# A change to a kernel

A Trainium2 kernel in Tile for eight cores. Each change is traced through the code before it is run; then its result is given, and at the end why.

## The inputs

From the reference program:

~~~python
kernel_name = 'mk_macaron_d2_jaxref_r8_5182d2'
~~~

The reference program's inputs, by name, type and shape, before any split over the cores:

~~~text
L0_attn_hidden_states: bfloat16 [2, 1024, 256]
L0_attn_Wq: bfloat16 [256, 256]
L0_attn_Wk: bfloat16 [256, 256]
L0_attn_Wv: bfloat16 [256, 256]
L0_attn_Wo: bfloat16 [256, 256]
L0_ffn_proj1: bfloat16 [1024, 256]
L0_ffn_proj1_bias: bfloat16 [1024]
L0_ffn_proj2: bfloat16 [256, 1024]
L0_ffn_proj2_bias: bfloat16 [256]
L0_ffn_gate_w: bfloat16 [256, 8]
L1_attn_Wq: bfloat16 [2048, 256]
L1_attn_Wk: bfloat16 [512, 256]
L1_attn_Wv: bfloat16 [512, 256]
L1_attn_Wo: bfloat16 [256, 2048]
L1_attn_bo: bfloat16 [256]
L1_ffn_W1: bfloat16 [6, 1024, 256]
L1_ffn_B1: bfloat16 [6, 1024]
L1_ffn_W2: bfloat16 [6, 256, 1024]
L1_ffn_B2: bfloat16 [6, 256]
L1_ffn_LN_G: bfloat16 [5, 256]
L1_ffn_LN_B: bfloat16 [5, 256]
~~~

## The kernel

This version passes the check below.

~~~python
import numpy as np
import ml_dtypes
from contextlib import ExitStack
from concourse import mybir, bass
from concourse.masks import make_identity
dt = mybir.dt
AF = mybir.ActivationFunctionType
ALU = mybir.AluOpType
AX = mybir.AxisListType
BF = dt.bfloat16
F32 = dt.float32
EPS = 1e-5
BETA = 0.5
LO, HI = 1e-20, 1e20
def input_shard_spec():
    return {}
def _tables():
    t = np.arange(8)[:, None] + 8 * np.arange(128)[None, :]
    p = np.arange(128)
    inv = 1.0 / (10000.0 ** (np.arange(0, 16, 2, dtype=np.float64) / 16.0))
    ang = t[:, None, :] * inv[p % 8][None, :, None]
    sgn = np.where(p % 16 < 8, -1.0, 1.0)[None, :, None]
    cs = np.concatenate([np.cos(ang), np.sin(ang) * sgn], axis=2).astype(np.float32)
    R, r = p // 16, p % 16
    q = np.arange(16)
    c = np.arange(8)
    m = (8 * r + R)[None, :, None] <= (8 * q[None, None, :] + c[:, None, None])
    neg = np.zeros((8, 128, 128), np.float32)
    for g in range(4):
        neg[:, 32 * g:32 * g + 16, :] = np.where(m, 0.0, -1e30).transpose(0, 2, 1)
    eye = np.tile((p[:, None] % 32 == q[None, :]).astype(np.float32), (8, 1, 4))
    hm = np.concatenate([p[:, None] // 16 == c[None, :], (p[:, None] // 16) % 2 == np.arange(2)[None, :]],
                        axis=1).astype(np.float32)
    key = (128 * np.arange(8)[:, None, None] + 8 * np.arange(16)[None, None, :]
           + np.arange(8)[None, :, None]).reshape(-1)
    full = (key[None, None, :] <= t[:, :, None]).astype(ml_dtypes.bfloat16)
    f32 = np.concatenate([cs, np.tile(hm, (8, 1, 1))], axis=2)
    keep = np.repeat(m.astype(np.float32), 4, axis=2)
    b16 = np.concatenate([neg, eye, keep], axis=2).astype(ml_dtypes.bfloat16)
    tab = np.concatenate([f32, np.ascontiguousarray(b16).view(np.float32)], axis=2)
    return np.ascontiguousarray(tab), full
def kernel(tc, ins, outs):
    nc = tc.nc
    out = outs[0]
    V, S, G, T = nc.vector, nc.scalar, nc.gpsimd, nc.tensor
    tab_np, full_np = _tables()
    tab_d = nc.inline_tensor(tab_np, name="tables")
    full_d = nc.inline_tensor(full_np, name="full_mask")
    GRP = [list(range(8))]
    with tc.sbuf_pool(name="const", bufs=1) as cp, \
            tc.sbuf_pool(name="work", bufs=2) as wp, \
            tc.psum_pool(name="psum", bufs=1) as pp, \
            tc.manual_schedule(engines={mybir.EngineType.Pool, mybir.EngineType.PE, mybir.EngineType.SP,
                                        mybir.EngineType.Activation, mybir.EngineType.DVE}):
        ab = {"es": ExitStack()}
        def banks(nm):
            ab["es"].close()
            ab["es"] = ExitStack()
            ab["pool"] = ab["es"].enter_context(tc.psum_pool(name=nm, bufs=1))
        def A(shape):
            return ab["pool"].tile(shape, F32, name="A", tag="A", bufs=4)
        def A2():
            return ab["pool"].tile([128, 2, 512], F32, name="AA", tag="AA", bufs=2)
        banks("psA0")
        def Y(shape, dtype=F32):
            if "spare" in ab:
                return A(shape)
            return pp.tile(shape, dtype, name="Y", tag="Y", bufs=2)
        def TP(shape, dtype=BF):
            return pp.tile(shape, dtype, name="T", tag="T", bufs=2)
        def W(shape, dtype, tag, bufs=2):
            return wp.tile(shape, dtype, name=tag, tag=tag, bufs=bufs)
        es0 = ExitStack()
        ap0 = es0.enter_context(tc.sbuf_pool(name="a0", bufs=1))
        pida = nc.scalar.partition_id()
        def wT(src, kt, cols, nm, pool=cp, eng=None):
            t_ = pool.tile([128, kt, cols], BF, name=nm)
            (eng or nc.sync).dma_start_transpose(out=t_[:], in_=src[:, :])
            return t_
        vecg = ap0.tile([20, 128], BF, name="vecg")
        nc.sync.dma_start(out=vecg[0:10], in_=ins["L1_ffn_LN_G"].rearrange("n (a p) -> (n a) p", p=128))
        nc.sync.dma_start(out=vecg[10:20], in_=ins["L1_ffn_LN_B"].rearrange("n (a p) -> (n a) p", p=128))
        b2p = cp.tile([128, 256], BF, name="b2p")
        nc.sync.dma_start(out=b2p[:], in_=ins["L0_ffn_proj2_bias"][:].partition_broadcast(128))
        xb = ap0.tile([128, 2, 256], BF, name="xb")
        Xv = ins["L0_attn_hidden_states"].rearrange("b (p j) d -> j p b d", j=8)
        nc.scalar.dma_start(out=xb[:], in_=Xv[bass.ds(pida, 1)].rearrange("j p b d -> (j p) b d"))
        wz = ap0.tile([128, 512], BF, name="wz")
        V.memset(wz[:], 0.0)
        p1r = cp.tile([128, 1024], BF, name="p1r")
        V.memset(p1r[:], 0.0)
        nc.scalar.dma_start(out=p1r[0:1, :], in_=ins["L0_ffn_proj1_bias"].rearrange("(a p) -> a p", a=1))
        tab = cp.tile([128, 394], F32, name="tab")
        nc.scalar.dma_start(out=tab[:], in_=tab_d[bass.ds(pida, 1)].rearrange("j p f -> (j p) f"))
        cs = tab[:, 0:256].rearrange("p (a f) -> p a f", a=2)
        hm = tab[:, 256:266]
        mneg = tab[:, 266:330].bitcast(BF)
        eye = tab[:, 330:362].bitcast(BF).rearrange("p (h q) -> p h q", q=16)
        keep = tab[:, 362:394].bitcast(BF)
        def table(func):
            S.preload_act_table(func)
        table(AF.Gelu)
        p1T = wT(ins["L0_ffn_proj1"], 2, 1024, "p1T")
        p2T = wT(ins["L0_ffn_proj2"], 8, 256, "p2T")
        b1r = ap0.tile([128, 1024], BF, name="b1r")
        V.memset(b1r[:], 0.0)
        nc.sync.dma_start(out=b1r[0:6, :], in_=ins["L1_ffn_B1"][:, :])
        wkT = wT(ins["L0_attn_Wk"], 2, 256, "wkT", ap0)
        wvT = wT(ins["L0_attn_Wv"], 2, 256, "wvT", ap0)
        wqT = wT(ins["L0_attn_Wq"], 2, 256, "wqT", ap0)
        W1T = [wT(ins["L1_ffn_W1"][i], 2, 1024, f"W1T{i}") for i in range(2)]
        idn = cp.tile([128, 128], BF, name="idn")
        make_identity(nc, idn[:])
        nhalf = cp.tile([128, 1], F32, name="nhalf")
        G.memset(nhalf[:], -0.5)
        ones = cp.tile([128, 1], F32, name="ones")
        G.memset(ones[:], 1.0)
        stl = [cp.tile([128, 9], F32, name=f"st{k}") for k in range(4)]
        for k in range(4):
            V.memset(stl[k][:, 6:8], 0.0)
            V.memset(stl[k][:, 8:9], 256.0 * EPS)
        def warm(n, lhsT=None):
            for _ in range(n):
                T.matmul(out=A([128, 512])[:], lhsT=wz[:, 0:128] if lhsT is None else lhsT, rhs=wz[:],
                         start=True, stop=True)
        warm(13)
        onr = cp.tile([128, 128], BF, name="onr")
        V.memset(onr[:], 1.0)
        cnt = [0]
        x0 = [xb[:, 0, :], xb[:, 1, :]]
        xt = [[cp.tile([128, 256], F32, name=f"x{k}_{b}")[:] for b in range(2)] for k in range(3)]
        nh1 = [cp.tile([128, 256], BF, name=f"nh1_{b}") for b in range(2)]
        nb1 = [cp.tile([128, 256], BF, name=f"nb1_{b}") for b in range(2)]
        nbs = cp.tile([128, 256], BF, name="nbs")
        h1t = cp.tile([128, 8, 128], BF, name="h1t")
        def ln_stat(src, to=None):
            st = stl[cnt[0] % 4]
            cnt[0] += 1
            mv, rs = to or (W([128, 2], F32, "mv", 4), W([128, 1], F32, "rs", 4))
            V.bn_stats(out=st[:, 0:6], in_=src)
            V.bn_aggr(out=mv[:], in_=st[:])
            G.tensor_tensor(out=rs[:], in0=mv[:, 1:2], in1=nhalf[:], op=ALU.pow)
            return mv, rs
        def ln_norm(src, mv, rs, nh=None):
            if nh is None:
                nh = W([128, 256], BF, "nh", 4)
            V.tensor_scalar(out=nh[:], in0=src, scalar1=mv[:, 0:1], scalar2=rs[:],
                            op0=ALU.subtract, op1=ALU.mult)
            return nh
        def ln_hat(src, nh=None):
            return ln_norm(src, *ln_stat(src), nh)
        def to_T(nh, dst):
            evac(trans(nh), dst, None)
        def evac(tp, dst=None, off=BETA):
            if dst is None:
                dst = W([128, 2, 128], BF, "nT")[:]
            if off is None:
                V.tensor_copy(out=dst, in_=tp[:])
            else:
                V.tensor_scalar(out=dst, in0=tp[:], scalar1=off, scalar2=None, op0=ALU.add)
            return dst
        def trans(nh):
            tp = TP([128, 2, 128])
            for k in range(2):
                T.transpose(out=tp[:, k, :], in_=nh[:, k * 128:(k + 1) * 128], identity=idn[:])
            return tp
        def mm1(nT, w1, brow=None, hT=None, hook=None):
            if hT is None:
                hT = W([128, 8, 128], BF, "hT", 3)
            for half in range(2):
                ps = A([128, 4, 128])
                for j in range(4):
                    hc = half * 4 + j
                    hs = slice(hc * 128, (hc + 1) * 128)
                    for k in range(2):
                        T.matmul(out=ps[:, j, :], lhsT=w1[:, k, hs], rhs=nT[:, k, :],
                                 start=k == 0, stop=k == 1 and brow is None)
                    if brow is not None:
                        T.matmul(out=ps[:, j, :], lhsT=brow[:, hs], rhs=onr[:], start=False, stop=True)
                if half == 0 and hook is not None:
                    hook()
                for j in range(0, 4, 2):
                    S.activation(out=hT[:, 4 * half + j:4 * half + j + 2, :], in_=ps[:, j:j + 2, :], func=AF.Gelu)
            return hT
        def mm2a(hT, w2, nb, y=None):
            y = Y([128, 256]) if y is None else y
            T.matmul(out=y[:], lhsT=idn[:], rhs=nb, start=True, stop=False)
            for hc in range(4):
                T.matmul(out=y[:], lhsT=hT[:, hc, :], rhs=w2[:, hc, :], start=False, stop=False)
            return y
        def mm2b(y, hT, w2):
            for hc in range(4, 8):
                T.matmul(out=y[:], lhsT=hT[:, hc, :], rhs=w2[:, hc, :], start=False, stop=hc == 7)
        st_ = [{}, {}]
        GAP = []
        def ready(t):
            d = st_[t]
            d["nT"] = evac(trans(d["nh"]), None, d["off"])
            if d.get("nbl") is not None:
                d.pop("nbl")()
        def half_step(t, w1, w2, post, other=None):
            d = st_[t]
            hT = mm1(d["nT"], w1, p1r if w1 is p1T else None)
            y = mm2a(hT, w2, d["nb"])
            if other is not None:
                other()
            mm2b(y, hT, w2)
            post(t, y)
        def post_mid(i, nh_out=None, nb_out=None):
            def f(t, y, st=None):
                d = st_[t]
                mv, rs = st or ln_stat(y[:])
                yc = W([128, 256], BF, "yc")
                V.tensor_scalar(out=yc[:], in0=y[:], scalar1=mv[:, 0:1], scalar2=None, op0=ALU.subtract)
                nh = W([128, 256], BF, "nh", 4) if nh_out is None else nh_out[t]
                V.tensor_scalar(out=nh[:], in0=yc[:], scalar1=rs[:], scalar2=None, op0=ALU.mult)
                nb = W([128, 256], BF, "nb", 4) if nb_out is None else nb_out[t]
                V.tensor_tensor(out=nb[:], in0=nh[:], in1=G_b[:, i, :], op=ALU.mult)
                if GAP:
                    GAP.pop(0)()
                d.update(nh=nh, nb=nb[:], off=BETA)
                add = lambda: G.tensor_tensor(out=nb[:], in0=nb[:], in1=LB1[:, i, :], op=ALU.add)
                if nb_out is None:
                    d["nbl"] = add
                else:
                    add()
            return f
        def start1(t, src, nh_out=None, nb_out=None, st=None):
            d = st_[t]
            nh = ln_norm(src, *(st or ln_stat(src)), nh_out)
            nb = W([128, 256], BF, "nb", 4) if nb_out is None else nb_out
            V.tensor_tensor(out=nb[:], in0=nh[:], in1=B2_0[:], op=ALU.add)
            d.update(nh=nh, nb=nb[:], off=BETA)
        def resid(dst, src):
            def f(t, y):
                V.scalar_tensor_tensor(out=dst[t], in0=y[:], scalar=0.5, in1=src[t], op0=ALU.mult, op1=ALU.add)
            return f
        def then(f, g):
            def h(t, y):
                f(t, y)
                g(t)
            return h
        def start0(t, src):
            d = st_[t]
            d.update(nh=ln_hat(src), nb=b2p[:], off=None)
        def flag_sum(sums, n):
            ok = W([128, n], F32, "ok", 1)
            V.tensor_scalar(out=ok[:], in0=sums, scalar1=LO, scalar2=None, op0=ALU.is_gt)
            V.scalar_tensor_tensor(out=ok[:], in0=sums, scalar=HI, in1=ok[:], op0=ALU.is_lt, op1=ALU.mult)
            okr = W([128, 1], F32, "okr", 1)
            V.tensor_reduce(out=okr[:], in_=ok[:], axis=AX.X, op=ALU.add)
            return okr
        def flag_reduce(okr):
            f = TP([1, 1], F32)
            T.matmul(out=f[:], lhsT=okr[:], rhs=ones[:], start=True, stop=True)
            fi = W([1, 1], dt.int32, "fi", 1)
            V.tensor_copy(out=fi[:], in_=f[:])
            return fi
        def load_flag(fi, n):
            _, (v,) = nc.values_load_multi_w_load_instructions(
                fi[:], min_val=0, max_val=n * 128, skip_runtime_bounds_check_because="a count of n*128 flags")
            return v
        def safe_head(fp, scale, nd):
            sm, p, pt, qf, kf, vf = (fp[k] for k in ("sm", "p", "pt", "qf", "kf", "vf"))
            for half in range(2):
                ps = A([128, 512])
                sl = slice(half * 512, half * 512 + 512)
                T.matmul(out=ps[:], lhsT=qf, rhs=kf[:, sl], start=True, stop=True)
                V.tensor_tensor(out=sm[:, sl], in0=ps[:], in1=m01[:, sl], op=ALU.mult)
            V.tensor_tensor(out=sm, in0=sm, in1=fp["mneg"], op=ALU.add)
            mx = W([128, 1], F32, "mx", 1)
            V.tensor_reduce(out=mx[:], in_=sm, axis=AX.X, op=ALU.max)
            V.tensor_scalar(out=sm, in0=sm, scalar1=mx[:], scalar2=None, op0=ALU.subtract)
            S.activation(out=p, in_=sm, func=AF.Exp, scale=scale)
            for half in range(2):
                tp = TP([128, 4, 128])
                for j in range(4):
                    T.transpose(out=tp[:, j, :], in_=p[:, (half * 4 + j) * 128:(half * 4 + j + 1) * 128],
                                identity=idn[:])
                V.tensor_copy(out=pt[:, half * 4:half * 4 + 4, :], in_=tp[:])
            c = Y([128, nd + 1])
            for kb in range(8):
                T.matmul(out=c[:], lhsT=pt[:, kb, :], rhs=vf[:, kb, :], start=kb == 0, stop=kb == 7)
            rc = W([128, 1], F32, "rcf", 1)
            V.reciprocal(out=rc[:], in_=c[:, nd:nd + 1])
            return c, rc
        def scratch(t0, t1, t2, t3, nd):
            fp = {"sm": t0.bitcast(F32), "kf": t1[:, 0:1024], "mneg": t1[:, 1024:2048],
                  "p": t2[:, 0:1024], "pt": t2[:, 1024:2048].rearrange("p (k f) -> p k f", f=128),
                  "qf": t3[:, 0:128], "cf": t3[:, 128:256],
                  "vf": t3[:, 256:256 + 8 * (nd + 1)].rearrange("p (k f) -> p k f", k=8)}
            V.tensor_scalar(out=fp["mneg"], in0=m01[:], scalar1=1.0, scalar2=3e38,
                            op0=ALU.subtract, op1=ALU.mult)
            return fp
        ap = ap0
        KG = ap.tile([128, 2, 8, 2, 128], BF, name="KG")
        VG = ap.tile([128, 2, 8, 272], BF, name="VG")
        P0 = [ap.tile([128, 16, 128], BF, name=f"P0_{k}") for k in range(8)]
        va = [ap.tile([128, 16, 17], BF, name=f"va{b}") for b in range(2)]
        kT = [ap.tile([128, 2, 128], BF, name=f"kT{b}") for b in range(2)]
        nTa = [ap.tile([128, 2, 128], BF, name=f"nTa{b}") for b in range(2)]
        qe = ap.tile([128, 2, 2, 2, 128], BF, name="qe")
        KB = ap.tile([128, 2, 2, 8, 8, 16], BF, name="KB")
        sums0 = ap.tile([128, 2, 16], F32, name="sums0")
        ctx0 = ap.tile([128, 2, 256], BF, name="ctx0")
        wkR = ap.tile([128, 2, 256], BF, name="wkR")
        wqR = ap.tile([128, 2, 256], BF, name="wqR")
        for b in range(2):
            G.memset(va[b][:, :, 16:17], 1.0)
        for kb in range(1, 6):
            G.memset(P0[kb][:, :, 0:16 * kb], 0.0)
        xa = xt[0]
        def rot(dst, src, f=G.tensor_copy):
            d4 = dst[:].rearrange("p k (h t e) -> p (k h) t e", t=2, e=8)
            s4 = src[:].rearrange("p k (h t e) -> p (k h) t e", t=2, e=8)
            for tw in range(2):
                f(out=d4[:, :, tw, :], in_=s4[:, :, 1 - tw, :])
        gT = cp.tile([128, 2, 6], F32, name="gT")
        lT = cp.tile([128, 2, 6], F32, name="lT")
        Lm = ap0.tile([128, 12, 128], BF, name="Lm")
        sel = ap0.tile([128, 6, 128], BF, name="sel")
        def prep_vec():
            gps = TP([128, 20])
            T.transpose(out=gps[:], in_=vecg[:], identity=idn[:20, :20])
            V.memset(gT[:, :, 0:1], 1.0)
            V.memset(lT[:, :, 0:1], -1.0 / 256.0)
            for k in range(2):
                V.tensor_copy(out=gT[:, k, 1:6], in_=gps[:, k:10:2])
                V.scalar_tensor_tensor(out=lT[:, k, 1:6], in0=gps[:, 10 + k:20:2], scalar=1.0 / BETA,
                                       in1=gT[:, k, 1:6], op0=ALU.mult, op1=ALU.subtract)
            V.tensor_scalar(out=lT[:, :, 1:6], in0=lT[:, :, 1:6], scalar1=1.0 / 256.0, scalar2=None, op0=ALU.mult)
        AS = [ap0.tile([128, 2, 512], BF, name=f"AS{i}") for i in range(2)]
        def prep_pe(i, half, alloc):
            sl = slice(half * 512, half * 512 + 512)
            aps = alloc()
            for k in range(2):
                T.matmul(out=aps[:], lhsT=Lm[:, 6 * k + i, :], rhs=W1T[i][:, k, sl], start=k == 0, stop=False)
                yield None
            T.matmul(out=aps[:], lhsT=sel[:, i, :], rhs=b1r[:, sl], start=False, stop=True)
            yield aps
        def prep_dv(i, half, src):
            sl = slice(half * 512, half * 512 + 512)
            for k in range(2):
                V.scalar_tensor_tensor(out=W1T[i][:, k, sl], in0=W1T[i][:, k, sl], scalar=gT[:, k, i:i + 1],
                                       in1=src, op0=ALU.mult, op1=ALU.add)
        def prep_act(i, half, dst):
            for aps in prep_pe(i, half, lambda: A([128, 512])):
                pass
            S.copy(out=dst, in_=aps[:])
        def prep_all():
            for i in range(2, 5):
                for half in range(2):
                    for aps in prep_pe(i, half, lambda: TP([128, 512], F32)):
                        if aps is not None:
                            prep_dv(i, half, aps[:])
                        yield
        PIECES = prep_all()
        def pieces(n):
            for _ in range(n):
                next(PIECES, None)
        cosb = cs[:, 0, :].unsqueeze(1).to_broadcast([128, 2, 128])
        sinb = cs[:, 1, :].unsqueeze(1).to_broadcast([128, 2, 128])
        def rope_mm(w, wr, nT, ps):
            for i, ww in enumerate((w, wr)):
                for d in range(2):
                    for k in range(2):
                        T.matmul(out=ps[:, i * 2 + d, :], lhsT=ww[:, k, d * 128:(d + 1) * 128],
                                 rhs=nT[:, k, :], start=k == 0, stop=k == 1)
        def rope_dve(ps, dst):
            rope_add(rope_mul(ps), dst)
        def rope_add(t, dst):
            V.tensor_tensor(out=dst, in0=t[0][:], in1=t[1][:], op=ALU.add)
        def rope_mul(ps):
            t1 = W([128, 2, 128], F32, "rt1")
            t2 = W([128, 2, 128], F32, "rt2")
            V.tensor_tensor(out=t1[:], in0=ps[:, 0:2, :], in1=cosb, op=ALU.mult)
            V.tensor_tensor(out=t2[:], in0=ps[:, 2:4, :], in1=sinb, op=ALU.mult)
            return t1, t2
        start0(0, x0[0])
        ready(0)
        warm(2)
        start0(1, x0[1])
        h0 = mm1(st_[0]["nT"], p1T, p1r)
        prep_vec()
        rot(wkR, wkT)
        y0 = mm2a(h0, p2T, b2p[:])
        ready(1)
        mm2b(y0, h0, p2T)
        resid(xa, x0)(0, y0)
        ln = ln_stat(xa[0])
        V.tensor_scalar(out=sel[:], in0=idn[:, 0:6].unsqueeze(2).to_broadcast([128, 6, 128]),
                        scalar1=1.0 / (256.0 * BETA), scalar2=None, op0=ALU.mult)
        st_[0].update(nh=ln_norm(xa[0], *ln))
        h1 = mm1(st_[1]["nT"], p1T, p1r)
        rot(wqR, wqT, S.copy)
        table(AF.Exp)
        to_T(st_[0]["nh"], nTa[0][:])
        V.tensor_copy(out=Lm[:], in_=lT[:].rearrange("p k n -> p (k n)").unsqueeze(2).to_broadcast([128, 12, 128]))
        y1 = mm2a(h1, p2T, b2p[:])
        mm2b(y1, h1, p2T)
        V.scalar_tensor_tensor(out=xa[1], in0=y1[:], scalar=0.5, in1=x0[1], op0=ALU.mult, op1=ALU.add)
        lnx = ln_stat(xa[1])
        with tc.collective(replica_groups=GRP, shared_outs=[KG[:], VG[:]], sems=4) as cc:
            incs = []
            def send0(b):
                incs.append(cc.remote_dma_broadcast_einops(
                    KG[:, b], kT[b][:], remote_sem=cc.sems[2 * b], repeat="R p b f -> S p R b f"))
                n = 0
                for a in range(8):
                    n += cc.remote_dma_broadcast_einops(
                        VG[:, b, a, :], va[b][16 * a:16 * a + 16].rearrange("p h e -> p (h e)"),
                        remote_sem=cc.sems[2 * b + 1], repeat="R r f -> S (R r) f")
                incs.append(n)
            def kv0(b):
                ps = A([128, 4, 128])
                rope_mm(wkT, wkR, nTa[b], ps)
                pv = A([128, 256])[:]
                for k in range(2):
                    T.matmul(out=pv, lhsT=nTa[b][:, k, :], rhs=wvT[:, k, :], start=k == 0, stop=k == 1)
                S.copy(out=va[b][:, :, 0:16], in_=pv.rearrange("p (h e) -> p h e", e=16))
                rope_dve(ps, kT[b][:])
            def q0m(b):
                ps = A([128, 4, 128])
                rope_mm(wqT, wqR, nTa[b], ps)
                return ps
            def q0v(b, t):
                q_ = W([128, 2, 128], BF, "q")
                rope_add(t, q_[:])
                for v_ in range(2):
                    V.tensor_scalar(out=qe[:, b, :, v_, :], in0=q_[:], scalar1=hm[:, 8 + v_:9 + v_], scalar2=None,
                                    op0=ALU.mult)
            kv0(0)
            send0(0)
            qp = q0m(0)
            prep_act(0, 0, AS[0][:, 0, :])
            to_T(ln_norm(xa[1], *lnx), nTa[1][:])
            q0v(0, rope_mul(qp))
            kv0(1)
            send0(1)
            prep_act(0, 1, AS[0][:, 1, :])
            qt1 = rope_mul(q0m(1))
            for half in range(2):
                prep_act(1, half, AS[1][:, half, :])
            warm(2)
            for kb in range(6, 8):
                G.memset(P0[kb][:, :, 0:16 * kb], 0.0)
            for b in range(2):
                cc.wait_inc(cc.sems[2 * b], incs[2 * b], acquire=[KG[:, b]])
                cc.wait_inc(cc.sems[2 * b + 1], incs[2 * b + 1], acquire=[VG[:, b]])
        m01 = cp.tile([128, 1024], BF, name="m01")
        pids = nc.sync.partition_id()
        W2T = []
        for i in range(2, 6):
            W1T.append(wT(ins["L1_ffn_W1"][i], 2, 1024, f"W1T{i}"))
        woT = wT(ins["L0_attn_Wo"], 2, 256, "woT", ap0)
        B2_b = ap0.tile([128, 6, 256], BF, name="B2_b")
        nc.sync.dma_start(out=B2_b[:], in_=ins["L1_ffn_B2"][:, :].partition_broadcast(128))
        G_b = cp.tile([128, 5, 256], BF, name="G_b")
        nc.sync.dma_start(out=G_b[:], in_=ins["L1_ffn_LN_G"][:, :].partition_broadcast(128))
        LB1 = cp.tile([128, 5, 256], BF, name="LB1")
        nc.sync.dma_start(out=LB1[:], in_=ins["L1_ffn_LN_B"][:, :].partition_broadcast(128))
        for i in range(6):
            W2T.append(wT(ins["L1_ffn_W2"][i], 8, 256, f"W2T{i}"))
        wk1 = wT(ins["L1_attn_Wk"], 2, 512, "wk1")
        wv1 = wT(ins["L1_attn_Wv"], 2, 512, "wv1")
        wq1 = wT(ins["L1_attn_Wq"], 2, 2048, "wq1")
        wo1 = wT(ins["L1_attn_Wo"], 16, 256, "wo1")
        nc.sync.dma_start(out=m01[:], in_=full_d[bass.ds(pids, 1)].rearrange("j p f -> (j p) f"))
        bo_b = cp.tile([128, 256], BF, name="bo_b")
        nc.sync.dma_start(out=bo_b[:], in_=ins["L1_attn_bo"][:].partition_broadcast(128))
        B2_0 = cp.tile([128, 256], BF, name="B2_0")
        xc, xd = xt[1], xt[2]
        def wo0(b, cT=None):
            if cT is None:
                cT = evac(trans(ctx0[:, b]), None, None)
            y = Y([128, 256])
            for k in range(2):
                T.matmul(out=y[:], lhsT=cT[:, k, :], rhs=woT[:, k, :], start=k == 0, stop=k == 1)
            V.tensor_tensor(out=xc[b], in0=y[:], in1=xa[b], op=ALU.add)
        SEQ = [(b, kbs) for b in range(2) for kbs in ((0,), (1,), (2,), (3,), (4, 5), (6, 7))]
        NS = len(SEQ)
        AT = {}
        def kb_copy(b):
            for d in range(2):
                V.tensor_copy(out=KB[:, b, d].rearrange("p k R r -> p R k r"),
                              in_=KG[:, b, :, d, :].rearrange("p R (k r) -> p R k r", r=16))
        def qk(s_, i):
            b, kbs = SEQ[s_]
            pa = AT[s_, i] = A2()
            off = 0
            for kb in kbs:
                n = 128 - 16 * kb
                for d in range(2):
                    for gi in range(2):
                        rows = slice(64 * i + 32 * gi, 64 * i + 32 * gi + 32)
                        T.matmul(out=pa[:, gi, off + 2 * d * n:off + 2 * d * n + 2 * n],
                                 lhsT=KB[rows, b, d, kb].rearrange("p R r -> p (R r)"),
                                 rhs=qe[rows, b, d, :, 16 * kb:128], start=d == 0 and off == 0, stop=False,
                                 skip_group_check=True)
                for gi in range(2):
                    rows = slice(64 * i + 32 * gi, 64 * i + 32 * gi + 32)
                    o_ = pa[:, gi, off:off + 4 * n].rearrange("p (h q) -> p h q", q=n)[:, :, 0:16]
                    T.matmul(out=o_, lhsT=mneg[rows, :], rhs=eye[rows], start=False, stop=True,
                             skip_group_check=True)
                off += 4 * n
            off = 0
            for kb in kbs:
                n = 128 - 16 * kb
                S.activation(out=P0[kb][:, 8 * i:8 * i + 8, 16 * kb:128].rearrange("p (g h) q -> p g h q", g=2),
                             in_=pa[:, :, off:off + 4 * n].rearrange("p g (h q) -> p g h q", q=n),
                             func=AF.Exp, scale=0.25)
                off += 4 * n
        def pv(s_, i):
            b, kbs = SEQ[s_]
            if kbs[0] == 0 and i == 0:
                if b == 1:
                    AT[b] = Y([128, 512])
                AT["C"] = AT[b]
            C = AT[b]
            for kb in kbs:
                for hp in range(8 * i, 8 * i + 8):
                    h = hp % 4 // 2 * 8 + hp // 4 * 2 + hp % 2
                    T.matmul(out=C[:, 17 * h:17 * h + 17], lhsT=P0[kb][:, hp, :],
                             rhs=VG[:, b, kb, 17 * h:17 * h + 17],
                             start=(kb == 0 and hp == 0), stop=(kb == 7 and hp == 15), skip_group_check=True)
        def fill(n):
            for _ in range(n):
                T.matmul(out=AT["C"][:, 272:512], lhsT=wz[:, 0:128], rhs=wz[:, 0:240], start=False, stop=False,
                         skip_group_check=True)
        def ctx_out(b):
            Cv = AT[b][:, 0:272].rearrange("p (h e) -> p h e", e=17)
            rc = sums0[:, b, :]
            V.reciprocal(out=rc, in_=Cv[:, :, 16])
            V.tensor_tensor(out=ctx0[:, b].rearrange("p (h e) -> p h e", e=16), in0=Cv[:, :, 0:16],
                            in1=rc.unsqueeze(2).to_broadcast([128, 16, 16]), op=ALU.mult)
        fin0 = then(resid(xd, xc), lambda t: start1(t, xd[t], nh1[t], nb1[t]))
        def front0(hook, mid, post, y0=None, ln=None):
            h0 = mm1(st_[0]["nT"], p1T, p1r, None, hook)
            mid()
            y0 = mm2a(h0, p2T, b2p[:], y0)
            mm2b(y0, h0, p2T)
            post()
            resid(xd, xc)(0, y0)
            ln = ln_stat(xd[0], ln)
            mm1(st_[1]["nT"], p1T, p1r, h1t)
            return y0, ln
        def tail0a():
            AT["c"] = evac(trans(ctx0[:, 0]), None, None)
        def tail0b():
            wo0(0, AT["c"])
            AT["ln"] = ln_stat(xc[0])
        def tail0c():
            st_[0].update(nh=ln_norm(xc[0], *AT["ln"]), nb=b2p[:], off=None)
        EXTRA = {(1, 1): lambda: kb_copy(1), (5, 1): lambda: ctx_out(0), (8, 0): tail0a, (9, 0): tail0b,
                 (9, 1): tail0c, (10, 1): lambda: ready(0)}
        NPC = (0, 0, 0, 2, 0, 2, 2, 1, 1, 1, 0, 0)
        NFL = (2, 2, 1, 0, 1, 0, 0, 1, 1, 1, 1, 0)
        for e in (T, V, S):
            e.addr_align(256, max_nops=0)
        kb_copy(0)
        q0v(1, qt1)
        banks("psB")
        qk(0, 0)
        qk(0, 1)
        AT[0] = AT["C"] = Y([128, 512])
        T.matmul(out=AT["C"][:, 272:512], lhsT=wz[:, 0:128], rhs=wz[:, 0:240], start=True, stop=False,
                 skip_group_check=True)
        fill(10)
        for i in range(2):
            for half in range(2):
                prep_dv(i, half, AS[i][:, half, :])
        for s_ in range(NS):
            if s_ + 1 < NS:
                qk(s_ + 1, 0)
                qk(s_ + 1, 1)
            for i in range(2):
                pv(s_, i)
                if (s_, i) == (5, 1):
                    fill(NFL[s_])
                if (s_, i) in EXTRA:
                    EXTRA[s_, i]()
                pieces(NPC[s_])
                if (s_, i) != (5, 1):
                    fill(NFL[s_])
        G.tensor_copy(out=B2_0[:], in_=B2_b[:, 0, :])
        G.tensor_tensor(out=LB1[:], in0=LB1[:], in1=B2_b[:, 1:6, :], op=ALU.add)
        banks("psA1")
        table(AF.Gelu)
        ctx_out(1)
        def tail1a():
            AT["c"] = evac(trans(ctx0[:, 1]), None, None)
        def tail1b():
            wo0(1, AT["c"])
            ln = ln_stat(xc[1])
            AT["ok"] = flag_sum(sums0[:].rearrange("p b h -> p (b h)"), 32)
            st_[1].update(nh=ln_norm(xc[1], *ln), nb=b2p[:], off=None)
        A5 = cp.tile([128, 2, 512], BF, name="A5")
        def tail1c():
            for half in range(2):
                prep_act(5, half, A5[:, half, :])
            ready(1)
            AT["fi"] = flag_reduce(AT["ok"])
        y0, ln0 = front0(tail1a, tail1b, tail1c)
        fi = AT["fi"]
        v = load_flag(fi, 32)
        with tc.If(v != 32 * 128, preferred_fallthrough_block=False):
            ab["spare"] = True
            fp = scratch(*[P0[k][:].rearrange("p h q -> p (h q)") for k in range(4)], 16)
            with tc.For_i(0, 2) as lb:
                with tc.For_i(0, 2) as ld:
                    V.tensor_copy(out=fp["kf"], in_=KB[:, bass.ds(lb, 1), bass.ds(ld, 1)]
                                  .rearrange("p b d k R r -> p (b d k R r)"))
                    with tc.For_i(0, 8) as lh:
                        qv = [qe[:, bass.ds(lb, 1), bass.ds(ld, 1), v_, :].rearrange("p b d q -> p (b d q)")
                              for v_ in range(2)]
                        V.tensor_tensor(out=fp["qf"], in0=qv[0], in1=qv[1], op=ALU.add)
                        V.tensor_tensor(out=fp["qf"], in0=fp["qf"],
                                        in1=hm[:, bass.ds(lh, 1)].to_broadcast([128, 128]), op=ALU.mult)
                        V.tensor_copy(out=fp["vf"], in_=VG[:, bass.ds(lb, 1), :, bass.ds((ld * 8 + lh) * 17, 17)]
                                      .rearrange("p b k e -> p (b k) e"))
                        c, rcf = safe_head(fp, 0.25, 16)
                        V.tensor_scalar(out=ctx0[:, bass.ds(lb, 1), bass.ds((ld * 8 + lh) * 16, 16)]
                                        .rearrange("p b e -> p (b e)"), in0=c[:, 0:16],
                                        scalar1=rcf[:], scalar2=None, op0=ALU.mult)
            for b in range(2):
                wo0(b)
            start0(0, xc[0])
            ready(0)
            front0(None, lambda: start0(1, xc[1]), lambda: ready(1), y0, ln0)
            del ab["spare"]
        start1(0, xd[0], nh1[0], nb1[0], ln0)
        es0.close()
        xe, xf = xt[0], xt[1]
        ap = cp
        es1 = ExitStack()
        ap = es1.enter_context(tc.sbuf_pool(name="a1", bufs=1))
        KG = ap.tile([128, 2, 8, 4, 128], BF, name="K1G")
        VG = ap.tile([128, 2, 8, 516], BF, name="V1G")
        RO, RS = [], []
        o = 0
        for kb in range(8):
            RO.append(o)
            RS.append(4 * (128 - 32 * (kb // 2)))
            o += RS[-1]
        NP = 3
        P1 = [ap.tile([128, o], BF, name=f"P1_{k}") for k in range(NP)]
        va = [ap.tile([128, 4, 129], BF, name=f"va1_{b}") for b in range(2)]
        nT2 = ap.tile([128, 2, 2, 128], BF, name="nT2")
        kT = [ap.tile([128, 4, 128], BF, name=f"k1T{b}") for b in range(2)]
        Q1 = ap.tile([128, 4, 2, 128, 4], BF, name="Q1")
        KB = ap.tile([128, 2, 4, 8, 8, 16], BF, name="KB1")
        sums1 = ap.tile([128, 8, 4], F32, name="sums1")
        cT1 = ap.tile([128, 4, 2, 128, 4], BF, name="cT1")
        def kv1(b):
            ps = A([128, 4, 128])
            for j in range(4):
                for k in range(2):
                    T.matmul(out=ps[:, j, :], lhsT=wk1[:, k, j * 128:(j + 1) * 128], rhs=nT2[:, k, b, :],
                             start=k == 0, stop=k == 1)
            V.tensor_copy(out=kT[b][:], in_=ps[:])
            pv = A([128, 4, 128])
            for k in range(2):
                T.matmul(out=pv[:], lhsT=nT2[:, k, b, :], rhs=wv1[:, k, :], start=k == 0, stop=k == 1)
            S.copy(out=va[b][:, :, 0:128], in_=pv[:])
        def q1(b, kv, eng):
            ps = A([128, 4, 128])
            for g in range(4):
                h = kv * 4 + g
                for k in range(2):
                    T.matmul(out=ps[:, g, :], lhsT=wq1[:, k, h * 128:(h + 1) * 128], rhs=nT2[:, k, b, :],
                             start=k == 0, stop=k == 1)
            eng(out=Q1[:, kv, b].rearrange("p q g -> p g q"), in_=ps[:])
        y1 = mm2a(h1t, p2T, b2p[:])
        ready(0)
        mm2b(y1, h1t, p2T)
        fin0(1, y1)
        def gap1(n):
            k, q = n % 2, n // 2
            sl = slice(q * 256, q * 256 + 256)
            V.scalar_tensor_tensor(out=W1T[5][:, k, sl], in0=W1T[5][:, k, sl], scalar=gT[:, k, 5:6],
                                   in1=A5[:].rearrange("p h f -> p (h f)")[:, sl], op0=ALU.mult, op1=ALU.add)
            if n < 2 * NP:
                for kb in range(1 + 4 * (n % 2), 5 + 4 * (n % 2), 2):
                    G.memset(P1[n // 2][:, RO[kb]:RO[kb] + 64], 0.0)
        fin = then(resid(xe, xd), lambda t: st_[t].update(nh=ln_hat(xe[t])))
        def blocks1(lo, hi):
            for i in range(lo, hi):
                pf = post_mid(i) if i < 5 else fin
                half_step(0, W1T[i], W2T[i], pf, lambda: ready(1))
                half_step(1, W1T[i], W2T[i], pf,
                          (lambda: ready(0)) if i < 5 else (lambda: to_T(st_[0]["nh"], nT2[:, :, 0, :])))
        GAP.extend(lambda n=n: gap1(n) for n in range(8))
        blocks1(0, 2)
        for b in range(2):
            G.memset(va[b][:, :, 128:129], 1.0)
        with tc.collective(replica_groups=GRP, shared_outs=[KG[:], VG[:]], sems=4) as cc:
            incs = []
            def send1(b):
                incs.append(cc.remote_dma_broadcast_einops(
                    KG[:, b], kT[b][:], remote_sem=cc.sems[2 * b], repeat="R p b f -> S p R b f"))
                n = 0
                for a in range(8):
                    n += cc.remote_dma_broadcast_einops(
                        VG[:, b, a, :], va[b][16 * a:16 * a + 16].rearrange("p h e -> p (h e)"),
                        remote_sem=cc.sems[2 * b + 1], repeat="R r f -> S (R r) f")
                incs.append(n)
            blocks1(2, 6)
            table(AF.Exp)
            kv1(0)
            send1(0)
            q1(0, 0, S.copy)
            q1(0, 1, S.copy)
            to_T(st_[1]["nh"], nT2[:, :, 1, :])
            kv1(1)
            send1(1)
            q1(0, 2, S.copy)
            q1(0, 3, V.tensor_copy)
            q1(1, 0, S.copy)
            q1(1, 1, S.copy)
            for b in range(2):
                cc.wait_inc(cc.sems[2 * b], incs[2 * b], acquire=[KG[:, b]])
                cc.wait_inc(cc.sems[2 * b + 1], incs[2 * b + 1], acquire=[VG[:, b]])
        def wo1a(b, lo, hi, y=None):
            if y is None:
                y = Y([128, 256])
            for h in range(lo, hi):
                T.matmul(out=y[:], lhsT=cT1[:, h // 4, b, :, h % 4], rhs=wo1[:, h, :],
                         start=h == 0, stop=h == 15)
            return y
        def wo1f(b):
            xp = W([128, 256], F32, "xp")
            V.tensor_tensor(out=xp[:], in0=xe[b], in1=bo_b[:], op=ALU.add)
            y = wo1a(b, 0, 16)
            V.tensor_tensor(out=xf[b], in0=y[:], in1=xp[:], op=ALU.add)
        def kb1(u):
            b, kv = divmod(u, 4)
            V.tensor_copy(out=KB[:, b, kv].rearrange("p k R r -> p R k r"),
                          in_=KG[:, b, :, kv, :].rearrange("p R (k r) -> p R k r", r=16))
        def qk1(u, kb):
            b, kv = divmod(u, 4)
            n = 4 * (128 - 16 * kb)
            ps = A([128, 512])[:, 0:n]
            T.matmul(out=ps, lhsT=KB[:, b, kv, kb].rearrange("p R r -> p (R r)"),
                     rhs=Q1[:, kv, b, 16 * kb:128, :], start=True, stop=True)
            o = RO[kb] + 64 * (kb % 2)
            S.activation(out=P1[u % NP][:, o:o + n], in_=ps, func=AF.Exp)
            eng = V if u < 2 else G
            if kb % 2 == 1 and kb < 7:
                d = P1[u % NP][:, RO[kb - 1]:RO[kb - 1] + 2 * (RS[kb] + 64)] \
                    .rearrange("p (a f) -> p a f", a=2)[:, :, 0:64]
                eng.tensor_tensor(out=d, in0=d, in1=keep.unsqueeze(1).to_broadcast([128, 2, 64]), op=ALU.mult)
            elif kb >= 6:
                d = P1[u % NP][:, o:o + 64]
                eng.tensor_tensor(out=d, in0=d, in1=keep, op=ALU.mult)
        CT = {}
        def pv1(u, m, lo, hi):
            b, kv = divmod(u, 4)
            if m % 2 == 0 and lo == 0:
                CT[m // 2] = Y([128, 2, 129])
            C = CT[m // 2]
            for kb in range(lo, hi):
                o = RO[kb] + (m - kb // 2) * 128
                T.matmul(out=C[:, m % 2, :], lhsT=P1[u % NP][:, o:o + 128], rhs=VG[:, b, kb, 129 * kv:129 * kv + 129],
                         start=kb == 0, stop=kb == 2 * m + 1)
        def ev1(u, mm):
            if mm == 0:
                CT["x", u] = W([128, 4, 128], BF, "ctx1")
            C = CT[mm]
            rc = sums1[:, u, 2 * mm:2 * mm + 2]
            V.reciprocal(out=rc, in_=C[:, :, 128])
            V.tensor_tensor(out=CT["x", u][:, 2 * mm:2 * mm + 2, :], in0=C[:, :, 0:128],
                            in1=rc.unsqueeze(2).to_broadcast([128, 2, 128]), op=ALU.mult)
        def tr1(u, mm):
            b, kv = divmod(u, 4)
            if mm == 0:
                CT["t"] = TP([128, 4, 128])
            tp = CT["t"]
            for m in range(2 * mm, 2 * mm + 2):
                T.transpose(out=tp[:, m, :], in_=CT["x", u][:, m, :], identity=idn[:])
            if mm == 1:
                V.tensor_copy(out=cT1[:, kv, b].rearrange("p q g -> p (q g)"),
                              in_=tp[:].rearrange("p m f -> p (m f)"))
        PV = {0: ((0, 0, 2),), 1: ((1, 0, 4),), 2: ((2, 0, 3),), 3: ((2, 3, 6),), 4: ((3, 0, 3),), 5: ((3, 3, 6),),
              6: ((3, 6, 8),), 7: ()}
        def step1(u, kb):
            if 0 <= u < 8:
                for a in PV[kb]:
                    pv1(u, *a)
                if kb == 1:
                    ev1(u, 0)
                if kb == 6:
                    ev1(u, 1)
                if kb == 5:
                    tr1(u, 0)
            if kb == 2 and 0 <= u - 1 < 7:
                tr1(u - 1, 1)
        T.addr_align(256, 128, max_nops=0)
        for e in (V, S):
            e.addr_align(256, max_nops=0)
        kb1(0)
        for u in range(8):
            for kb in range(8):
                qk1(u, kb)
                step1(u - 1, kb)
                if kb == 2 and u + 1 < 8:
                    kb1(u + 1)
                if u == 0 and kb in (1, 3):
                    q1(1, 2 + kb // 2, V.tensor_copy)
                if u == 5 and kb == 3:
                    wo1f(0)
                if u == 6 and kb == 1:
                    AT["ln"] = ln_stat(xf[0])
                if u == 6 and kb == 5:
                    start1(0, xf[0], st=AT["ln"])
                if u == 7 and kb == 3:
                    ready(0)
        table(AF.Gelu)
        for kb in range(8):
            step1(7, kb)
        xp1 = W([128, 256], F32, "xp")
        V.tensor_tensor(out=xp1[:], in0=xe[1], in1=bo_b[:], op=ALU.add)
        yw = wo1a(1, 0, 12)
        tr1(7, 1)
        h0 = mm1(st_[0]["nT"], W1T[0], None, None, lambda: wo1a(1, 12, 16, yw))
        def front1(mid, h0, post, y0=None, ln=None):
            mid()
            y0 = mm2a(h0, W2T[0], st_[0]["nb"], y0)
            mm2b(y0, h0, W2T[0])
            post()
            ln = ln_stat(y0[:], ln)
            mm1(st_[1]["nT"], W1T[0], None, h1t)
            return y0, ln
        def mid1():
            V.tensor_tensor(out=xf[1], in0=yw[:], in1=xp1[:], op=ALU.add)
            ln = ln_stat(xf[1])
            AT["ok"] = flag_sum(sums1[:].rearrange("p b h -> p (b h)"), 32)
            nh = ln_norm(xf[1], *ln)
            V.tensor_tensor(out=nbs[:], in0=nh[:], in1=B2_0[:], op=ALU.add)
            st_[1].update(nh=nh, nb=nbs[:], off=BETA)
        def post1():
            ready(1)
            AT["fi"] = flag_reduce(AT["ok"])
        y0, ln0 = front1(mid1, h0, post1)
        fi = AT["fi"]
        v = load_flag(fi, 32)
        with tc.If(v != 32 * 128, preferred_fallthrough_block=False):
            ab["spare"] = True
            fp = scratch(*[P1[k][:, 0:2048] for k in range(3)], KG[:, 0].rearrange("p a b c -> p (a b c)"), 128)
            with tc.For_i(0, 2) as lb:
                with tc.For_i(0, 4) as lk:
                    V.tensor_copy(out=fp["kf"], in_=KB[:, bass.ds(lb, 1), bass.ds(lk, 1)]
                                  .rearrange("p b d k R r -> p (b d k R r)"))
                    V.tensor_copy(out=fp["vf"], in_=VG[:, bass.ds(lb, 1), :, bass.ds(lk * 129, 129)]
                                  .rearrange("p b k e -> p (b k) e"))
                    with tc.For_i(0, 4) as lg:
                        V.tensor_copy(out=fp["qf"], in_=Q1[:, bass.ds(lk, 1), bass.ds(lb, 1), :, bass.ds(lg, 1)]
                                      .rearrange("p k b q g -> p (k b q g)"))
                        c, rcf = safe_head(fp, 1.0, 128)
                        V.tensor_scalar(out=fp["cf"], in0=c[:, 0:128], scalar1=rcf[:], scalar2=None, op0=ALU.mult)
                        tp = TP([128, 128])
                        T.transpose(out=tp[:], in_=fp["cf"], identity=idn[:])
                        V.tensor_copy(out=cT1[:, bass.ds(lk, 1), bass.ds(lb, 1), :, bass.ds(lg, 1)]
                                      .rearrange("p k b q g -> p (k b q g)"), in_=tp[:])
            for b in range(2):
                wo1f(b)
            start1(0, xf[0])
            ready(0)
            front1(lambda: start1(1, xf[1], None, nbs), mm1(st_[0]["nT"], W1T[0]), lambda: ready(1), y0, ln0)
            del ab["spare"]
        es1.close()
        esf = ExitStack()
        fpool = esf.enter_context(tc.sbuf_pool(name="fin", bufs=1))
        ob = [fpool.tile([128, 256], BF, name=f"ob{b}") for b in range(2)]
        OG = [fpool.tile([128, 8, 256], BF, name=f"OG{b}") for b in range(2)]
        ov = out.rearrange("b (p j) d -> b p j d", j=8)
        with tc.collective(replica_groups=GRP, shared_outs=[OG[0][:], OG[1][:]], sems=2) as cc:
            post_mid(0)(0, y0, ln0)
            y1 = mm2a(h1t, W2T[0], nbs[:])
            ready(0)
            mm2b(y1, h1t, W2T[0])
            post_mid(0)(1, y1)
            for i in range(1, 6):
                pf = post_mid(i) if i < 5 else resid([o_[:] for o_ in ob], xf)
                half_step(0, W1T[i], W2T[i], pf, lambda: ready(1))
                half_step(1, W1T[i], W2T[i], pf, (lambda: ready(0)) if i < 5 else None)
            for b in range(2):
                inc = cc.remote_dma_broadcast_einops(OG[b][:], ob[b][:], remote_sem=cc.sems[b],
                                                     repeat="R p f -> S p R f")
                cc.wait_inc(cc.sems[b], inc, acquire=[OG[b][:]])
                (nc.sync if b == 0 else nc.scalar).dma_start(out=ov[b], in_=OG[b][:])
        esf.close()
        ab["es"].close()
~~~

## The check

Each version is built for the chip and then run in the instruction-level simulator with its race detector on. The run must end, and the outputs must be finite and agree with the reference within bounds. A version can fail by a data race, a semaphore race, a deadlock, NaN or inf, wrong values, a read of memory that it has not written, or a refusal by the build. The simulator fills memory that was never written with NaN and refuses most reads of bytes that still belong to an earlier tile. Tile gives a tile its slot at its first write; tiles of one tag take their slots in the order in which the code first writes them, while other ready work may be reordered; a deadlock over slots is found when the kernel is built. The race detector takes semaphore waits and drains, with what follows from them, as order. Queue order serves between TensorE's matmuls and transposes, except in the row-tile case below; on another engine it does not order a compute instruction's write after an earlier compute instruction's read, whatever the distance. It also counts as data races, when nothing orders them, two engines on one PSUM bank and 32-partition quadrant, reads included; two matmuls from different row tiles of one tiling mode into one bank and quadrant; and two Pool instructions in which different Q7 cores both read or both write the same 16 partitions, the cores being counted from each operand's start partition. A wait on an engine's compute instruction covers its earlier compute instructions. Most reads of SBUF or PSUM bytes last written under another tensor's name are refused, padding included.

## Change 1, to the kernel above

~~~diff
--- before.py
+++ after.py
@@ -837,9 +837,14 @@
             nh = ln_norm(xf[1], *ln)
             V.tensor_tensor(out=nbs[:], in0=nh[:], in1=B2_0[:], op=ALU.add)
             st_[1].update(nh=nh, nb=nbs[:], off=BETA)
+        def dense(n):
+            for _ in range(n):
+                T.matmul(out=A([128, 512])[:], lhsT=idn[:], rhs=p2T[:, 0:2, :], start=True, stop=True)
         def post1():
+            dense(2)
             ready(1)
             AT["fi"] = flag_reduce(AT["ok"])
+            dense(1)
         y0, ln0 = front1(mid1, h0, post1)
         fi = AT["fi"]
         v = load_flag(fi, 32)
~~~

### Trace

1. The single hunk has three parts.
 - It defines `dense(n)`, which issues n TensorE matmuls. Each goes into a fresh `A([128, 512])` (tag `A`, `bufs=4`, pool `psA1`), with `lhsT=idn[:]` and `rhs=p2T[:, 0:2, :]`.
 - `post1` calls `dense(2)` before `ready(1)`.
 - `post1` calls `dense(1)` after `flag_reduce`.
 No semaphore, SBUF tile or existing index changes.

2. Operand legality.
 - `idn` is [128,128] BF and `p2T` is [128,8,256] BF, so `p2T[:, 0:2, :]` is 128 partitions by 2×256 = 512 contiguous bf16 columns. The moving operand is at its 128×512 limit.
 - The output is [128,512] F32 = 2048 bytes per partition, one PSUM bank exactly. The Trainium skill's PSUM page gives 2 KiB per bank and one bank per matmul, so the size fits.
 - Does a 3-D moving operand against a 2-D output get refused? `qk1` writes the 2-D `ps` of up to 512 columns from `Q1[:, kv, b, 16*kb:128, :]`, which is 3-D with the same element count. That is the same form, with equal counts, so no shape rule is broken.
 - K is 128 and M is 128, so there is one full-array tile position and no row tiling.

3. Who wrote the operands?
 - `idn` comes from `make_identity` in `cp`.
 - `p2T` comes from `p2T = wT(ins["L0_ffn_proj2"], 8, 256, "p2T")`, with the default pool `cp`. Its transpose DMA fills all eight kt planes.
 - Could either have been freed by then? `es0.close()` frees only `a0`, and `es1.close()` frees `a1` later. `cp` stays open throughout, and nothing rewrites `p2T`: of the weights, `gap1` and `prep_dv` touch only `W1T`. TensorE last read it in `mm2b(y1, h1t, p2T)`, so its load was already waited for. The bytes are written and finite.

4. Which pool does `A` reach? `banks("psA1")` was the last call to `banks`, and `ab["pool"]` is closed only at the very end. `ab["spare"]` was removed by `del ab["spare"]` at the end of the first If's body and is set again only inside the second, after `post1`. The four A banks plus two Y and two T make eight, as before; `dense` adds no tag.

5. Slots, in the order of first writes.
 - The last A tiles before `front1` are `qk1(7,6)`, `qk1(7,7)`, then h0's halves a and b from `mm1(st_[0]["nT"], W1T[0], ...)`. Call their slots s0, s1, s2, s3.
 - `dense(2)`: d1 goes to s0 and d2 to s1. The former readers are the `AF.Exp` activations of `(7,6)` and `(7,7)`. Their outputs in `P1` were consumed by `pv1(7, ...)` before this point, so they are complete.
 - `dense(1)`: d3 goes to s2, after the Gelu reads of half a. `mm2a(h0, ...)` already needed those, ahead of d3 on TensorE.
 - Then `mm1(st_[1]["nT"], ..., h1t)`: half 0 goes to s3, whose Gelu reads fed `mm2b`; half 1 goes to s0, where the last access is d1 on TensorE.

6. Can the wait for s0 or s2 close a cycle? Each release depends on ScalarE work that precedes it and needs nothing from the new matmuls. d1 to d3 have no readers, so each tile is released after its own matmul, just as `warm(13)` cycles thirteen unread tiles through four slots. `ready(1)` and `flag_reduce` allocate from tag `T`, not `A`. No circular wait is found.

7. Does reuse produce a bank conflict?
 - d1 to d3 are written by TensorE alone, and each waits for ScalarE's release of its bank.
 - Half 1 overwriting d1 in s0 is TensorE after TensorE. MATMULs complete in program order by the Trainium skill's TensorE page, and neither is row-tiled.
 - While VectorE evacuates `ready(1)`'s T tile or reads `f`, d3 runs in an A bank, a different one. VectorE's later `ln_stat(y0[:])` reads a Y bank.

8. Could an accumulation group be broken? `start=True` clears bits across a bank. The groups nearby are `y0`, in a Y bank and finished by `mm2b` with `stop=hc == 7`; `yw`, also in a Y bank and finished in the hook; and `f`, in a T bank. No open group lives in s0, s1 or s2. The next `mm1` opens each of its groups with `start=k == 0`, so d1's data is not added.

9. Control flow. The fallback inside the If passes `lambda: ready(1)` as `post`, so `post1` with its two calls of `dense` runs once, outside any dynamic loop. `AT["fi"]` is still set before `fi = AT["fi"]`. The name `dense` shadows nothing in the printed kernel.

10. Weighing: no value changes, since the products are discarded. The riskiest access is d3's write into h0's first bank; the `hT` dependence of `mm2a(h0, W2T[0], ...)` together with the slot release closes it. The change acts as clock warming for TensorE, and the forecast is a pass.

Verdict before the run: it passes the check (chance of passing: 96 in 100).

### Result

The version passed the check.

## Why change 1 passed

A near version deadlocked:

~~~text
concourse.bass_interp.DeadlockException: Deadlock detected!
Core 0, ins I-1499, BassTilePoolBoundary (release boundary of pool a0) from kernel.py::632 deadlocked waiting for instruction I-2899, InstMatmult from kernel.py::124 to complete in instruction I-1499
Core 0, ins I-1499, BassTilePoolBoundary (release boundary of pool a0) from kernel.py::632 deadlocked waiting for instruction I-2901, InstMatmult from kernel.py::124 to complete in instruction I-1499
Core 0, ins I-1500, BassTilePoolBoundary (alloc boundary of pool a1) from kernel.py::636 deadlocked waiting for instruction I-1499, BassTilePoolBoundary (release boundary of pool a0) from kernel.py::632 to complete in instruction I-1500
[cut]
~~~

From that version to this one:

~~~diff
--- before.py
+++ after.py
@@ -838,8 +838,12 @@
             V.tensor_tensor(out=nbs[:], in0=nh[:], in1=B2_0[:], op=ALU.add)
             st_[1].update(nh=nh, nb=nbs[:], off=BETA)
+        def dense(n):
+            for _ in range(n):
+                T.matmul(out=A([128, 512])[:], lhsT=idn[:], rhs=p2T[:, 0:2, :], start=True, stop=True)
         def post1():
-            warm(2)
+            dense(2)
             ready(1)
             AT["fi"] = flag_reduce(AT["ok"])
+            dense(1)
         y0, ln0 = front1(mid1, h0, post1)
         fi = AT["fi"]
~~~

The place where it could most easily break is the operands of the added matmuls. They run after `es0.close()`, which releases pool a0, and after a1 was opened and used.

`dense` reads `lhsT=idn[:]` and `rhs=p2T[:, 0:2, :]`. `idn` is allocated with `cp.tile`, and `p2T` comes from `wT(...)`, whose default is `pool=cp`. That pool stays open, so no pool boundary ahead of the added matmuls waits for them.

The near version called `warm(2)` at the same spot. `warm` reads `wz`, allocated by `wz = ap0.tile(...)` in a0. By the message, the release boundary of a0 waits for two matmuls from line 124, which is the `T.matmul` in `warm`. Of the calls of `warm`, only the `warm(2)` in `post1` comes after `es0.close()`, so these are its two matmuls. The alloc boundary of a1 waits for that release. The matmuls themselves stand in the code after the attention work on a1's tiles, whose results lead into `h0`. The cut message does not print that last link, but the code supplies it: a0 waits for the matmuls, a1 waits for a0, and TensorE, whose matmuls this kernel's `tc.manual_schedule` keeps in program order, reaches these two only after work that needs a1.

The rule comes from the message together with the code: a pool's release waits for every access to its tiles, even one written after the close. The added `dense(1)` keeps to the same two `cp` operands.

On a chip. No chip run of this version is shown, and a pass in the simulator leaves that open.

The trace in hindsight. Step 3 decided it: it asked whether either operand had been freed, and closed the question with `cp` against `es0.close()`. It did not mention `wz` or the boundary cycle, but its reason is the one that matters.

Step 10 names "d3's write into h0's first bank" as the riskiest access; the near run shows the operand's pool was the riskier point.

The recount of step 5 holds: the h0 halves take s2 and s3, the added tiles take s0, s1 and s2, and the next `mm1` takes s3 and s0. 

The pass settles the doubts about slot cycles and operand shape under the builder and simulator. The clock warming proposed in step 10 is a guess that the check does not measure.

To carry over. When filler matmuls are added after a pool has been closed and another opened, check which pool each operand was allocated in: a late read of the closed pool's tile can hold back its release and deadlock the build.
